# Transformer block with piecewise causal attention and a low-rank feed-forward

A Trainium2 kernel in raw Bass, and a series of changes to it. Each change is traced through the code, then its result is given.

The kernel runs a transformer block over 16 chunks of 512 tokens: layer norms, a feed-forward with a merged low-rank weight, projections, and causal attention for four heads at a time over 16 iterations. `order()` gives every engine one table of slots, and each engine walks the slots in its own program, so the slots fix only the issue order on each queue. TensorE makes scores into `score`, VectorE and ScalarE raise them into the five `rp` buffers, GpSimd and ScalarE square them, and `values` accumulates each window in one of two `y_ps` banks, with the linear part coming from `st` times `qT` and, on diagonal tiles, from `lin`. The sync engine stores results to DRAM scratch and reloads `qs`, `ks`, `vt`, `qT` and `st` for the next iteration. Counting semaphores order all cross-engine work, such as `pv_done` per tile, `y_copied` per window and 16 increments per DMA.

## The inputs

The reference program's inputs, by name, type and shape:

~~~text
L0_attn_x: float32 [4, 2048, 256]
L0_attn_W_attn: float32 [256, 768]
L0_attn_W_proj: float32 [256, 256]
L0_ffn_W: float32 [256, 256]
L0_ffn_b: float32 [256]
L0_ffn_V_r: float32 [256, 32]
L0_ffn_C: float32 [256, 32]
~~~

## The kernel

This version passes the check below. Parts that the changes do not touch are left out, as marked.

~~~python
from contextlib import ExitStack
from dataclasses import dataclass
import concourse.bass as bass
from concourse import mybir
F32 = mybir.dt.float32
BF16 = mybir.dt.bfloat16
ALU = mybir.AluOpType
ACT = mybir.ActivationFunctionType
AX = mybir.AxisListType
P = 128
BATCH, SEQ, DM = 4, 2048, 256
HEADS, HD = 16, 16
KC = DM // P
CH = 512
NB = CH // P
NCH = BATCH * SEQ // CH
CPB = SEQ // CH
QH = 4
QUADS = HEADS // QH
ITERS = BATCH * QUADS
RANK = 32
STRIP = 32
QD = QH * HD
QR = QD + 2
SPLITS = 3
PAIRS = [(0, 0), (0, 1), (0, 2), (1, 0), (1, 1), (2, 0)]
KROWS = len(PAIRS) * HD
EPS = 1e-5
SCALE = HD ** -0.5
X_INT = -100.0
SLOPE = 1.0 / X_INT
BOUND = 0.99 * -X_INT
DIVISOR = 1000.0
RISE = -SLOPE / 2
ONE = 1.0 - RISE * RISE
S_BUFS, RP_BUFS, L_BUFS = 2, 5, 5
LAG, SQUARE_LAG = 3, 1
TILES = []
# ... lines 39 to 42 left out
NT = len(TILES)
NHALF = 2 * NT
DIAG = [t for t, (c, kb, off) in enumerate(TILES) if kb >= NB * c]
FIRST = [min(t for t, x in enumerate(TILES) if x[0] == c) for c in range(CPB)]
LAST = [max(t for t, x in enumerate(TILES) if x[0] == c) for c in range(CPB)]
KEY_FIRST = [min(t for t, x in enumerate(TILES) if x[1] // NB == kc) for kc in range(CPB)]
KEY_LAST = [max(t for t, x in enumerate(TILES) if x[1] // NB == kc) for kc in range(CPB)]
OFF_DIAG = [t for t in range(NT) if t not in DIAG]
WHOLE = OFF_DIAG[3::4] + [t for t in DIAG if TILES[t][2] >= 2 * P]
def shared(T):
    return T % NT not in WHOLE
def act_raises(H):
    return shared(H // 2) and H % 2 == 1
def diag_index(T):
    return T // NT * len(DIAG) + DIAG.index(T % NT)
def diag_tile(D):
    return D // len(DIAG) * NT + DIAG[D % len(DIAG)]
def is_diag(T):
    return T % NT in DIAG
def diag_halves(H):
    return 2 * diag_index(H // 2) + H % 2 + 1
PIECES = {"z1T": 1, "z2T": 1, "z3T": 1, "qT": 2, "k": 4, "kT": 1, "state": 1, "v": 4, "ffn": 4, "out": 4, "proj": 4}
EMPTIER = {"z1T": "act", "z2T": "act", "z3T": "act", "qT": "act", "k": "act", "kT": "act", "v": "act",
           "state": "dve", "ffn": "dve", "out": "dve", "proj": "dve"}
COUNT = {"z1T": 2, "z2T": 2, "z3T": 2, "qT": 2, "k": 2, "kT": 2, "state": NB, "v": 2, "ffn": 2, "out": 2, "proj": 2}
A_FULL = {"z1T": (32, 34), "ffn": (38, 42), "z2T": (61, 63), "ln1": 8, "ln2": 45}
B_FULL = {"qT": (0, 6), "k": (8, 12), "v": (16, 20), "kT": (46, 52), "state": (48, 54, 56, 58)}
C_FULL = {"proj": (24, 28), "ln3": 32, "z3T": (65, 67), "out": (71, 75)}
A_FIRST = {"z1T": (12, 13), "ffn": (14, 18), "z2T": (34, 35), "ln1": 0, "ln2": 22}
A_EARLY = {"z1T": (12, 13), "ffn": (16, 20), "z2T": (38, 39), "ln1": 0, "ln2": 24}
B_EARLY = {"qT": (0, 2), "k": (4, 8), "kT": (14, 15), "v": (24, 28), "state": (32, 33, 34, 35)}
C_HALF = {"proj": (0, 6), "ln3": 10, "z3T": (24, 26), "out": (28, 34)}
C_LATE = {"proj": (0, 4), "ln3": 8, "z3T": (20, 21), "out": (22, 26)}
C_SHORT = {"proj": (0, 4), "ln3": 8, "z3T": (20, 21), "out": (22, 26)}
HALVES_AFTER = 28
AGGR, SCALES, ROOT, NORM, BIAS = NB, NB + 3, NB + 4, NB + 4, 2 * NB + 4
@dataclass(eq=False)
class Job:
    kind: str
    chunk: int
    i: int
    start: int
    k: int = 0
    emptied: int = 0
    @property
    def who(self):
        return EMPTIER[self.kind]
    @property
    def empty_at(self):
        return self.start + PIECES[self.kind] + (1 if self.who == "act" else -1)
class Order:
    def __init__(self):
        self.n = 0
        self.halves = {}
        self.jobs = []
        self.ln = {}
        self.places = {}
        self.next_half = 0
    def stage(self, chunk, at, table):
        for kind, starts in table.items():
            if kind.startswith("ln"):
                self.ln[kind, chunk] = at + starts
                continue
            for i, start in enumerate(starts):
                self.jobs.append(Job(kind, chunk, i, at + start))
    def put_halves(self, slots):
        for s in slots:
            assert s not in self.halves
            self.halves[s] = self.next_half
            self.next_half += 1
    def stretch(self, length, slots=()):
        self.put_halves([self.n + s for s in slots])
        at = self.n
        self.n += length
        return at
# ... lines 118 to 134 left out
    def made(self, kind, chunk, i):
        return self.place[kind, chunk, i].k + 1
    def emptied(self, kind, chunk, i):
        x = self.place[kind, chunk, i]
        return x.who, x.emptied
def spread(first, last, n):
    return [first + (last - first) * i // n for i in range(n)]
def order():
    o = Order()
    at = o.stretch(36)
    o.stage(0, at, A_FIRST)
    starts = []
    for c, length in enumerate((40, 40, 40, 44, 48)):
        at = o.stretch(length)
        o.stage(c, at, B_EARLY)
        o.stage(c + 1, at, A_EARLY)
        starts.append(at + HALVES_AFTER)
    starts[CPB] = o.n
    for c in range(CPB):
        o.put_halves(spread(starts[c], starts[c + 1], 2 * (LAST[c] + 1 - FIRST[c])))
    for n in range(1, ITERS):
        at = o.stretch(NHALF, range(NHALF))
        if n + CPB < NCH:
            o.stage(n + CPB, at, B_FULL)
        if n + CPB + 1 < NCH:
            o.stage(n + CPB + 1, at, A_FULL)
        if CPB <= n < ITERS - CPB:
# ... lines 162 to 217 left out
ORDER = order()
EARLY = CPB + 1
def build(nc, x_in, w_attn, w_proj, ffn_w, ffn_b, ffn_v, ffn_c, out):
    ctx = ExitStack()
    with ctx:
        def sb(name, shape, dt=F32):
            return ctx.enter_context(nc.sbuf_tensor(name, shape, dt))
        def ps(name, shape, dt=F32):
            return ctx.enter_context(nc.psum_tensor(name, shape, dt))
        def sem(name):
            return ctx.enter_context(nc.semaphore(name))
# ... lines 229 to 231 left out
        x1_d = nc.dram_tensor("x1_scratch", [NCH * CH, DM], F32, kind="Internal").ap()
        part_d = nc.dram_tensor("part_scratch", [NCH, P, 2, KC, SPLITS, CH], BF16, kind="Internal").ap()
        qT_d = nc.dram_tensor("qT_scratch", [NCH, KC, P, CH], F32, kind="Internal").ap()
        v_d = nc.dram_tensor("v_scratch", [NCH, P, QUADS, NB, QD], F32, kind="Internal").ap()
        st_d = nc.dram_tensor("state_scratch", [BATCH, CPB * NB + 1, QR, HEADS * STRIP], F32, kind="Internal").ap()
        y_d = nc.dram_tensor("y_scratch", [DM, NCH * CH], F32, kind="Internal").ap()
        ident = sb("ident", [P, P])
        w_ffn = sb("w_ffn", [P, KC, DM])
        w_qkv = sb("w_qkv", [P, KC, 3 * DM])
        w_out = sb("w_out", [P, KC, DM])
        bias_half = sb("bias_half", [P, DM])
        smask = sb("smask", [QR, DM])
        slope_mask = sb("slope_mask", [P, 2, P])
        rise = sb("rise", [P, 1])
        qs = sb("qs", [KROWS, QH, SEQ], BF16)
        ks = sb("ks", [KROWS, QH, SEQ], BF16)
        vt = sb("vt", [P, SEQ // P, QD])
        qT = sb("qT", [QR, SEQ])
        st = sb("st", [QR, SEQ // P, QH * STRIP])
        rp = [sb(f"rp{i}", [P, QH, CH]) for i in range(RP_BUFS)]
        lin = [sb(f"lin{i}", [P, QH, P]) for i in range(L_BUFS)]
        x_sb = sb("x_sb", [P, NB, DM])
        x1 = sb("x1", [P, NB, DM])
        z = sb("z", [P, NB, DM])
# ... lines 256 to 267 left out
        x2 = [sb(f"x2_{i}", [P, NB, DM]) for i in range(2)]
        z3 = sb("z3", [P, NB, DM])
        z3T = zT
        w_in = z3[:, 0:KC, :]
        vr_in, c_in = [rp[0][:, i, 0:KC * RANK].rearrange("p (k r) -> p k r", k=KC) for i in range(2)]
        vrT, cT = [rp[1][0:RANK, i, 0:DM] for i in range(2)]
        LNS = ("ln1", "ln2", "ln3")
        bnst = {k: sb(f"bnst_{k}", [P, NB, 6]) for k in LNS}
        mv = {k: sb(f"mv_{k}", [P, NB, 2]) for k in LNS}
        var = {k: sb(f"var_{k}", [P, NB]) for k in LNS}
        sd = {k: sb(f"sd_{k}", [P, NB]) for k in LNS}
        rstd = {k: sb(f"rstd_{k}", [P, NB]) for k in LNS}
        shift = {k: sb(f"shift_{k}", [P, NB]) for k in LNS}
        qk_max = sb("qk_max", [P, NCH, 2 * KC])
        qk_top = sb("qk_top", [P, 2 * KC])
        qk_prod = sb("qk_prod", [P, KC])
        head_bound = sb("head_bound", [1, HEADS])
        bound = sb("bound", [1, 1])
        no_low = sb("no_low", [1, 1], mybir.dt.int32)
        score = [ps(f"score{i}", [P, 2, CH]) for i in range(S_BUFS)]
        y_ps = [ps(f"y_ps{i}", [P, CH]) for i in range(2)]
        bank = [ps(f"bank{i}", [P, CH]) for i in range(2)]
        ffn_loaded = sem("ffn_loaded")
        bias_loaded = sem("bias_loaded")
        qkv_loaded = sem("qkv_loaded")
        out_loaded = sem("out_loaded")
        ident_ready = sem("ident_ready")
        filled = sem("filled")
        first_q_stored = sem("first_q_stored")
        first_k_stored = sem("first_k_stored")
        const_ready = sem("const_ready")
        setup_pe = sem("setup_pe")
        setup_act = sem("setup_act")
        st_zero = sem("st_zero")
        job_done = sem("job_done")
        emptied = {"act": sem("emptied_act"), "dve": sem("emptied_dve")}
        x_loaded = sem("x_loaded")
        x1_stored = sem("x1_stored")
        v_stored = sem("v_stored")
        qT_stored = sem("qT_stored")
        parts_stored = sem("parts_stored")
        st_stored = sem("st_stored")
        c_loaded = sem("c_loaded")
        out_stored = sem("out_stored")
        xb_ready = sem("xb_ready")
        x2b_ready = sem("x2b_ready")
        stats_done = {k: sem(f"stats_{k}") for k in LNS}
        aggr_done = {k: sem(f"aggr_{k}") for k in LNS}
        var_done = {k: sem(f"var_done_{k}") for k in LNS}
        sd_done = {k: sem(f"sd_done_{k}") for k in LNS}
        rstd_done = {k: sem(f"rstd_done_{k}") for k in LNS}
        norm_ready = {k: sem(f"norm_ready_{k}") for k in LNS}
        z_ready = {k: sem(f"z_ready_{k}") for k in LNS}
        split_step = sem("split_step")
        st_added = sem("st_added")
        k_loaded = [sem(f"k_loaded{c}") for c in range(CPB)]
        q_loaded = [sem(f"q_loaded{c}") for c in range(CPB)]
        v_loaded = [sem(f"v_loaded{c}") for c in range(CPB)]
# ... lines 326 to 347 left out
        low_stored = sem("low_stored")
        waits_met = {e.engine: sem(f"waits_met_{i}") for i, e in enumerate((nc.gpsimd, nc.sync))}
        CONSTS, FILLED = 8, 4
        LOADS = len(PAIRS)
        BASE = 16
# ... lines 353 to 362 left out
        def wait_alone(eng, signal, value):
            eng.wait_ge(signal, value)
            eng.sem_inc(waits_met[eng.engine], 1)
        def wait_emptied(eng, kind, chunk, i):
            who, value = o.emptied(kind, chunk, i)
            eng.wait_ge(emptied[who], value)
        def wait_raised(eng, H, v=1):
            who, value = o.raised[H]
            eng.wait_ge(raised[who], value - 1 + v)
        def wait_lin(eng, H, v=1):
            who, value = o.lin[H]
            eng.wait_ge(lin_done[who], value - 1 + v)
# ... lines 375 to 390 left out
        SPLIT = (1, 6, 6)
# ... lines 392 to 400 left out
        def _(sp):
# ... lines 402 to 411 left out
            def load_k(n, kc, where):
                b, g = n // QUADS, n % QUADS
                a = b * CPB + kc
                cols = slice(CH * kc, CH * kc + CH)
                for r, (_, k_part) in enumerate(PAIRS):
                    src = part_d[bass.ds(a, 1), bass.ds((g % 2) * QD, QD), 1, bass.ds(g // 2, 1), k_part, :]
                    sp.dma_start(ks[HD * r:HD * r + HD, :, cols],
                                 src.rearrange("o (u d) g t -> (o g d) u t", u=QH)).then_inc(where, 16)
            def load_v(n, kc, where):
                b, g = n // QUADS, n % QUADS
                a = b * CPB + kc
                sp.dma_start(vt[:, NB * kc:NB * kc + NB, :],
                             v_d[bass.ds(a, 1), :, bass.ds(g, 1), :, :].rearrange("o p g i d -> (o p) (g i) d")).then_inc(where, 16)
            def load_q(n, c, where):
                b, g = n // QUADS, n % QUADS
                a = b * CPB + c
                cols = slice(CH * c, CH * c + CH)
                for r, (q_part, _) in enumerate(PAIRS):
                    src = part_d[bass.ds(a, 1), bass.ds((g % 2) * QD, QD), 0, bass.ds(g // 2, 1), q_part, :]
                    sp.dma_start(qs[HD * r:HD * r + HD, :, cols],
                                 src.rearrange("o (u d) g t -> (o g d) u t", u=QH)).then_inc(where, 16)
            def load_qT(n, c, where):
                b, g = n // QUADS, n % QUADS
                a = b * CPB + c
                cols = slice(CH * c, CH * c + CH)
                sp.dma_start(qT[1:QD + 1, cols],
                             qT_d[bass.ds(a, 1), bass.ds(g // 2, 1), bass.ds((g % 2) * QD, QD), :]
                             .rearrange("o k p t -> (o k p) t")).then_inc(where, 16)
            def load_st(n, c, where):
                b, g = n // QUADS, n % QUADS
                sp.dma_start(st[:, NB * c:NB * c + NB, :],
                             st_d[bass.ds(b, 1), NB * c:NB * c + NB, :, bass.ds(g * QH * STRIP, QH * STRIP)]
                             .rearrange("o m r n -> (o r) m n")).then_inc(where, 16)
            def all_stored(chunks):
                sp.wait_ge(v_stored, chunks * 16)
                sp.wait_ge(qT_stored, chunks * 16)
                sp.wait_ge(parts_stored, chunks * 16)
                sp.wait_ge(st_stored, chunks * 16)
            def load_c(seq):
                c = seq % NCH
                b = c // CPB
                if seq < NCH:
                    last_window = (b * QUADS + QUADS - 1) * CPB + c % CPB
                    sp.wait_ge(y_stored[last_window % 2], (last_window // 2 + 1) * (16 * QH))
                    sp.wait_ge(x1_stored, (c + 1) * 16)
                if seq > 0:
                    wait_emptied(sp, "proj", seq - 1, 1)
                sp.dma_start(y_c[:], y_d[:, CH * c:CH * c + CH].rearrange("(k p) t -> p k t", p=P)).then_inc(c_loaded, 16)
                sp.dma_start(x1c[:], x1_d[CH * c:CH * c + CH, :].rearrange("(i p) d -> p i d", p=P)).then_inc(c_loaded, 16)
            def store_y(n, c):
                w = n * CPB + c
                sp.wait_ge(y_copied, w + 1)
                for h in range(QH):
                    sp.dma_start(y_d[(n % QUADS) * QD + h * HD:(n % QUADS) * QD + h * HD + HD,
                                     (n // QUADS) * SEQ + c * CH:(n // QUADS) * SEQ + c * CH + CH],
                                 y_sb[w % 2][STRIP * h:STRIP * h + HD, :]).then_inc(y_stored[w % 2], 16)
            at = {}
            def put(slot, what, *args):
                at.setdefault(slot, []).append((what, *args))
            for x in o.jobs:
# ... lines 472 to 491 left out
                    last_y = o.copy_slot[(x.chunk // CPB * QUADS + QUADS - 1) * CPB + x.chunk % CPB] if x.chunk < NCH else o.again
                    put(max(x.start - 12, last_y + 1), "c", x.chunk)
                if (x.kind, x.i) == ("out", 1):
                    put(x.empty_at + 1, "out", x.chunk)
            for n in range(ITERS):
                for c in range(CPB):
                    at.setdefault(o.copy_slot[n * CPB + c] + 1, []).insert(0, ("y", n, c))
                    if n + 1 < ITERS:
                        put(o.half_slot[2 * (n * NT + LAST[c]) + 1] + 2, "q", n + 1, c)
                        put(o.values_slot[n * NT + KEY_LAST[c]] + 1, "k", n + 1, c)
            def slot(s):
                for what, *args in at.get(s, ()):
                    if what == "x1":
                        a, = args
                        wait_emptied(sp, "ffn", a, 1)
                        if a + 1 < NCH:
                            sp.dma_start(x_sb[:], x_d[CH * (a + 1):CH * (a + 2), :].rearrange("(i p) d -> p i d", p=P)).then_inc(x_loaded, 16)
                        sp.dma_start(x1_d[CH * a:CH * a + CH, :].rearrange("(i p) d -> p i d", p=P), x1[:]).then_inc(x1_stored, 16)
                    if what == "qT":
                        b, = args
                        wait_emptied(sp, "qT", b, 1)
                        sp.dma_start(qT_d[b].rearrange("k p t -> p k t"), qkT[:, 0:KC, :]).then_inc(qT_stored, 16)
                    if what == "v":
# ... lines 515 to 531 left out
                    if what == "first q":
                        c, = args
                        cols = slice(CH * c, CH * c + CH)
                        if c == 0:
                            sp.wait_ge(filled, FILLED)
                        wait_emptied(sp, "qT", c, 0)
                        sp.dma_start(qT[1:QD + 1, cols], qkT[0:QD, 0, :]).then_inc(qT_loaded[c], 16)
                        sp.wait_ge(split_step, 12 * c + 3)
                        sp.dma_start(part_d[c, :, 0, 0], parts[:, 0, :, :]).then_inc(first_q_stored, 16)
# ... lines 541 to 552 left out
                    if what == "first st":
                        c, = args
                        sp.wait_ge(st_zero, 16 * BATCH)
                        sp.wait_ge(st_stored, (c + 1) * 16)
                        load_st(0, c, st_loaded[c])
                    if what == "q":
                        n, c = args
                        all_stored(n // QUADS * CPB + c + 1)
                        sp.wait_ge(qk_done, 2 * (2 * ((n - 1) * NT + LAST[c]) + 2))
                        sp.wait_ge(pv_done, (n - 1) * NT + FIRST[c] + 1)
                        load_q(n, c, q_loaded[c])
                        load_qT(n, c, qT_loaded[c])
                        load_st(n, c, st_loaded[c])
                    if what == "k":
                        n, c = args
                        sp.wait_ge(pv_done, (n - 1) * NT + KEY_LAST[c] + 1)
                        load_k(n, c, k_loaded[c])
                        load_v(n, c, v_loaded[c])
                    if what == "y":
                        store_y(*args)
                    if what == "c":
# ... lines 574 to 582 left out
            def correct(n):
# ... lines 584 to 589 left out
                for c in range(CPB):
# ... lines 591 to 595 left out
                    for dram, rows in strips:
                        sp.dma_start(dram, y_sb[1][rows, :]).then_inc(low_stored, 16)
                    wait_alone(sp, low_stored, (n * CPB + (c + 1)) * (16 * QH))
            lows(sp, correct, slot)
        @block.gpsimd
        def _(pool):
# ... lines 602 to 638 left out
            def add_bias(k, x, ready, chunk, i):
                if i == 0:
                    pool.wait_ge(z_ready[k], chunk + 1)
                ins = pool.tensor_tensor(x[:, i, :], x[:, i, :], bias_half[:], ALU.add)
                if i == NB - 1:
                    ins.then_inc(ready, 1)
            def mask(block, heads_in_it, fill=0.0):
                pool.affine_select(out=block, in_=block, compare_op=ALU.is_ge, fill=fill, base=0,
                                   pattern=[[0, heads_in_it], [1, P]], channel_multiplier=-1).then_inc(masked, 1)
            heads = st_new[:].rearrange("r m (h s) -> r m h s", h=HEADS)[:, :, :, 0:HD]
            def slot(s):
                H = o.halves.get(s)
                if H is not None and H % 2:
                    T = H // 2
                    off = TILES[T % NT][2]
                    buf = rp[T % RP_BUFS]
                    if is_diag(T) and shared(T):
                        wait_raised(pool, H)
                        mask(buf[:, 2:4, off:off + P], 2, -RISE)
                        wait_lin(pool, H)
                        mask(lin[diag_index(T) % L_BUFS][:, 2:4, :], 2)
                        wait_raised(pool, H - 1)
                        mask(buf[:, 0:2, off:off + P], 2)
                        pool.wait_ge(masked, o.masked[T] + 3)
                    elif is_diag(T):
                        wait_raised(pool, H)
                        mask(buf[:, :, off:off + P], QH)
                    if shared(T):
                        wait_raised(pool, H - 1)
                        half = buf[:, 0:2, off:CH]
                        pool.tensor_tensor(half, half, half, ALU.mult).then_inc(squared["pool"], 1)
                for k, chunk, step in o.steps.get(s, ()):
                    src, dst = {"ln1": (x_sb, z), "ln2": (x1, z), "ln3": (x2[chunk % 2], z3)}[k]
                    if 0 <= step - NORM < NB:
                        normalise(k, src, dst, chunk, step - NORM)
                    if 0 <= step - BIAS < NB and k != "ln2":
                        add_bias(k, src, xb_ready if k == "ln1" else x2b_ready, chunk, step - BIAS)
                for b, i, step in split_at.get(s, ()):
                    if b >= EARLY and step != 1:
                        split(pool, b, i, step)
                for x in o.empties.get(s - 1, ()):
                    if x.kind == "state":
                        b, i = x.chunk, x.i
                        wait_emptied(pool, "state", b, i)
                        if i == 0 and b > 0:
                            pool.wait_ge(st_stored, b * 16)
                        if i > 0 or b % CPB:
                            pool.wait_ge(st_added, b * NB + i)
                        add = st_add[i % 2][:].rearrange("r (h d) -> r h d", h=HEADS)
                        if i == 0 and b % CPB == 0:
                            if b == 0:
                                pool.wait_ge(st_zero, 16 * BATCH)
                            pool.tensor_copy(heads[:, 0], add).then_inc(st_added, 1)
                        else:
                            pool.tensor_tensor(heads[:, i], heads[:, (i - 1) % NB], add, ALU.add).then_inc(st_added, 1)
# ... lines 694 to 705 left out
        def _(act):
# ... lines 707 to 709 left out
            def empty_weights():
                for k in range(KC):
                    act.wait_ge(setup_pe, 2 + k)
                    nc.scalar.activation(w_ffn[:, k, :], y_ps[k][:, 0:DM], ACT.Copy, scale=0.5).then_inc(setup_act, 1)
                act.wait_ge(const_ready, CONSTS)
                act.wait_ge(filled, FILLED)
# ... lines 716 to 745 left out
            def copy_y(n, c):
                w = n * CPB + c
                act.wait_ge(pv_done, n * NT + LAST[c] + 1)
                if w >= 2:
                    act.wait_ge(y_stored[w % 2], (w // 2) * (16 * QH))
                nc.scalar.activation(y_sb[w % 2][:], y_ps[w % 2][:], ACT.Copy).then_inc(y_copied, 1)
            def slot(s):
                for x in o.empties.get(s, ()):
                    if x.who == "act":
                        empty(x)
                H = o.halves.get(s)
                if H is not None and act_raises(H):
                    T = H // 2
                    off = TILES[T % NT][2]
                    if T >= RP_BUFS:
                        act.wait_ge(pv_done, T - RP_BUFS + 1)
                    for v in range(2):
                        act.wait_ge(qk_done, 2 * H + v + 1)
                        nc.scalar.activation(rp[T % RP_BUFS][:, 2 + v, off:CH], score[H % S_BUFS][:, v, off:CH],
                                             ACT.Relu).then_inc(raised["act"], 1)
                        if is_diag(T):
                            D = diag_index(T)
                            if D >= L_BUFS:
                                act.wait_ge(pv_done, diag_tile(D - L_BUFS) + 1)
                            nc.scalar.activation(lin[D % L_BUFS][:, 2 + v, :], score[H % S_BUFS][:, v, off:off + P],
                                                 ACT.Copy, scale=SLOPE, bias=ONE).then_inc(lin_done["act"], 1)
                for T in o.squares.get(s, ()):
                    off = TILES[T % NT][2]
                    if is_diag(T):
                        act.wait_ge(masked, o.masked[T] + 1)
                    if shared(T):
                        wait_raised(act, 2 * T + 1)
                        part = rp[T % RP_BUFS][:, 2:4, off:CH]
                        nc.scalar.activation(part, part, ACT.Square, bias=rise[:]).then_inc(squared["act"], 1)
                    else:
                        wait_raised(act, 2 * T + 1)
                        whole = rp[T % RP_BUFS][:, :, off:CH]
                        nc.scalar.activation(whole, whole, ACT.Square).then_inc(squared["act"], 1)
                for b, i, step in split_at.get(s, ()):
                    if b >= EARLY and step == 1:
                        split(act, b, i, 1)
                for n, c in o.copies.get(s, ()):
                    copy_y(n, c)
                for k, chunk, step in o.steps.get(s, ()):
                    if step == ROOT:
                        act.wait_ge(var_done[k], chunk + 1)
                        nc.scalar.activation(sd[k][:], var[k][:], ACT.Sqrt).then_inc(sd_done[k], 1)
            for s in range(o.again):
                if s == o.place["z1T", 0, 0].empty_at:
                    empty_weights()
                slot(s)
            lows(act, lambda n: None, slot)
        @block.vector
        def _(dve):
            dve.sem_inc(low_added, BASE)
            nc.vector.memset(st_new[:], 0.0).then_inc(filled, 1)
            nc.vector.memset(k_sb[:], 1.0).then_inc(filled, 1)
            nc.vector.memset(qT[:], 1.0).then_inc(filled, 1)
            nc.vector.memset(y_sb[0][:], 0.0).then_inc(filled, 1)
            def aggregate(k, chunk):
                dve.wait_ge(stats_done[k], (chunk + 1) * NB)
                for i in range(NB):
                    nc.vector.bn_aggr(mv[k][:, i, :], bnst[k][:, i, :]).then_inc(aggr_done[k], 1)
                dve.wait_ge(aggr_done[k], (chunk + 1) * NB)
                nc.vector.tensor_scalar(var[k][:], mv[k][:, :, 1], EPS, None, ALU.add).then_inc(var_done[k], 1)
            def scales(k, chunk):
                dve.wait_ge(sd_done[k], chunk + 1)
                if chunk > 0:
                    dve.wait_ge(z_ready[k], chunk)
                nc.vector.reciprocal(rstd[k][:], sd[k][:]).then_inc(rstd_done[k], 1)
                dve.wait_ge(rstd_done[k], chunk + 1)
                nc.vector.scalar_tensor_tensor(shift[k][:], mv[k][:, :, 0], -1.0, rstd[k][:], ALU.mult, ALU.mult).then_inc(norm_ready[k], 1)
            def empty(x):
                kind, a, i, src = x.kind, x.chunk, x.i, bank[x.k % 2]
                done = emptied["dve"]
                two = src[:].rearrange("p (b d) -> p b d", b=2)
                dve.wait_ge(job_done, x.k + 1)
                if kind == "ffn":
                    if i == 0:
                        dve.wait_ge(xb_ready, a + 1)
                        if a > 0:
                            dve.wait_ge(x1_stored, a * 16)
                    nc.vector.tensor_tensor(x1[:, 2 * i:2 * i + 2, :], two, x_sb[:, 2 * i:2 * i + 2, :], ALU.add).then_inc(done, 1)
                if kind == "proj":
                    if i == 0:
# ... lines 831 to 833 left out
                    nc.vector.scalar_tensor_tensor(x2[a % 2][:, 2 * i:2 * i + 2, :], two, 1.0 / DIVISOR, x1c[:, 2 * i:2 * i + 2, :],
                                                   ALU.mult, ALU.add).then_inc(done, 1)
                if kind == "out":
                    if i == 0:
                        dve.wait_ge(x2b_ready, a + 1)
                    nc.vector.tensor_tensor(x2[a % 2][:, 2 * i:2 * i + 2, :], two, x2[a % 2][:, 2 * i:2 * i + 2, :], ALU.add).then_inc(done, 1)
                if kind == "state":
                    if a * NB + i >= 2:
                        dve.wait_ge(st_added, a * NB + i - 1)
                    nc.vector.tensor_tensor(st_add[i % 2][:], src[0:QR, 0:DM], smask[:], ALU.mult).then_inc(done, 1)
            def slot(s):
                for x in o.empties.get(s, ()):
                    if x.who == "dve":
                        empty(x)
                H = o.halves.get(s)
                if H is not None and not act_raises(H):
                    T, u = H // 2, H % 2
                    off = TILES[T % NT][2]
                    if u == 0 and T >= RP_BUFS:
                        dve.wait_ge(pv_done, T - RP_BUFS + 1)
                    for v in range(2):
                        dve.wait_ge(qk_done, 2 * H + v + 1)
                        nc.vector.tensor_scalar(rp[T % RP_BUFS][:, 2 * u + v, off:CH], score[H % S_BUFS][:, v, off:CH],
                                                0.0, RISE, ALU.max, ALU.add).then_inc(raised["dve"], 1)
                        if is_diag(T):
                            D = diag_index(T)
                            if u == 0 and D >= L_BUFS:
                                dve.wait_ge(pv_done, diag_tile(D - L_BUFS) + 1)
                            nc.vector.scalar_tensor_tensor(lin[D % L_BUFS][:, 2 * u + v, :], score[H % S_BUFS][:, v, off:off + P],
                                                           ONE / SLOPE, slope_mask[:, 0, :], ALU.add, ALU.mult).then_inc(lin_done["dve"], 1)
                for x in o.empties.get(s - 1, ()):
                    if x.kind in ("qT", "kT"):
                        j = x.i if x.kind == "qT" else KC + x.i
                        wait_emptied(dve, x.kind, x.chunk, x.i)
                        nc.vector.tensor_reduce(qk_max[:, x.chunk, j:j + 1], qkT[:, j, :],
                                                AX.X, ALU.max, apply_absolute_value=True).then_inc(bounded, 1)
                for b, i, step in split_at.get(s, ()):
                    if b < EARLY:
                        split(dve, b, i, step)
                for k, chunk, step in o.steps.get(s, ()):
                    x = {"ln1": x_sb, "ln2": x1, "ln3": x2[chunk % 2]}[k]
                    if step == 0:
                        if k == "ln1":
                            dve.wait_ge(x_loaded, (chunk + 1) * 16)
                        else:
                            wait_emptied(dve, "ffn" if k == "ln2" else "proj", chunk, 1)
                    if 0 <= step < NB:
                        nc.vector.bn_stats(bnst[k][:, step, :], x[:, step, :]).then_inc(stats_done[k], 1)
                    if step == AGGR:
                        aggregate(k, chunk)
                    if step == SCALES:
                        scales(k, chunk)
# ... lines 886 to 889 left out
            dve.wait_ge(bounded, NCH * 2 * KC)
            nc.vector.tensor_reduce(qk_top[:], qk_max[:].rearrange("p c g -> p g c"), AX.X, ALU.max).then_inc(bound_ready, 1)
            dve.wait_ge(bound_ready, 1)
            nc.vector.tensor_tensor(qk_prod[:], qk_top[:, 0:KC], qk_top[:, KC:2 * KC], ALU.mult).then_inc(bound_step, 1)
            dve.wait_ge(bound_transposed, 1)
            nc.vector.tensor_reduce(head_bound[:], bank[0][0:1, 0:DM].rearrange("p (h d) -> p h d", h=HEADS), AX.X, ALU.add).then_inc(bound_ready, 1)
            dve.wait_ge(bound_ready, 2)
            nc.vector.tensor_reduce(bound[:], head_bound[:], AX.X, ALU.max).then_inc(bound_ready, 1)
            dve.wait_ge(bound_ready, 3)
            nc.vector.tensor_scalar(no_low[:], bound[:], BOUND, None, ALU.is_lt).then_inc(bound_ready, 1)
            def correct(n):
                for h in range(NHALF):
# ... lines 902 to 904 left out
                    dve.wait_ge(low_scored, n * NHALF + (h + 1))
                    nc.vector.tensor_scalar(line, sc, -SLOPE, -1.0, ALU.mult, ALU.add).then_inc(low_line, 1)
                    dve.wait_ge(low_line, n * NHALF + (h + 1))
                    nc.vector.scalar_tensor_tensor(rp[1][:, 0:2, off:CH], sc, X_INT, line,
                                                   ALU.is_lt, ALU.mult).then_inc(low_ready, 1)
                    if h == 2 * LAST[c] + 1:
                        dve.wait_ge(low_summed, n * CPB + (c + 1))
                        dve.wait_ge(low_y_loaded, (n * CPB + (c + 1)) * (16 * QH))
                        nc.vector.tensor_tensor(y_sb[1][:], y_ps[0][:], y_sb[0][:], ALU.add).then_inc(low_added, 1)
            lows(dve, correct, slot)
        @block.tensor
        def _(pe):
            def mm(*args, start=True, stop=True):
                return nc.tensor.matmul(*args, start=start, stop=stop, skip_group_check=True)
            def strips(dst, w, src, start=True, stop=True):
                for j in range(0, w.shape[-1], STRIP):
                    part = slice(j, min(j + STRIP, w.shape[-1]))
                    ins = mm(dst[part], w[:, part], src, start=start, stop=stop)
                return ins
            pe.wait_ge(ident_ready, 2)
            pe.wait_ge(ffn_loaded, 16 * 3)
            for k in range(KC):
                nc.tensor.transpose(score[0][0:32, 0, P * k:P * k + P], vr_in[:, k, :], ident[:])
                ins = nc.tensor.transpose(score[0][0:32, 0, DM + P * k:DM + P * k + P], c_in[:, k, :], ident[:])
            ins.then_inc(setup_pe, 1)
            pe.wait_ge(setup_act, 2)
            for k in range(KC):
                for j in range(KC):
                    dst = y_ps[k][:, P * j:P * j + P]
                    mm(dst, w_in[:, j, P * k:P * k + P], ident[:], start=True, stop=False)
                    ins = mm(dst, vrT[:, P * k:P * k + P], cT[:, P * j:P * j + P], start=False, stop=True)
                ins.then_inc(setup_pe, 1)
            def transposes(dst, src, i):
                for blk in range(NB):
                    ins = nc.tensor.transpose(dst[:, P * blk:P * blk + P], src[:, blk, P * i:P * i + P], ident[:])
                return ins
            def job(x, piece):
# ... lines 942 to 948 left out
                if kind in ("z1T", "z2T", "z3T"):
                    name = {"z1T": "ln1", "z2T": "ln2", "z3T": "ln3"}[kind]
                    if first:
                        pe.wait_ge(z_ready[name], a + 1)
                    ins = transposes(dst, z3 if kind == "z3T" else z, i)
                if kind in ("ffn", "out", "proj", "v", "k"):
# ... lines 955 to 960 left out
                    if first and kind in ("ffn", "out"):
                        wait_emptied(pe, {"ffn": "z1T", "out": "z3T"}[kind], a, 1)
                    w = {"ffn": w_ffn, "out": w_ffn, "proj": w_out, "v": w_qkv[:, :, 2 * DM:], "k": w_qkv[:, :, DM:2 * DM]}[kind]
                    src = {"ffn": zT, "out": z3T, "proj": y_c, "v": z2T, "k": z2T}[kind]
                    blk = 2 * i + piece // 2
                    ins = strips(half, src[:, kc, P * blk:P * blk + P], w[:, kc, :], start=kc == 0, stop=kc == KC - 1)
                if kind == "qT":
                    if first and a == 0:
                        pe.wait_ge(qkv_loaded, 16)
                    if first:
                        wait_emptied(pe, "z2T", a, 1)
                    ins = strips(dst[:], w_qkv[:, kc, P * i:P * i + P], z2T[:, kc, :], start=kc == 0, stop=kc == KC - 1)
                if kind == "kT":
# ... lines 974 to 1000 left out
                                 qs[:, head, CH * c + off:CH * c + CH])
                    ins.then_inc(qk_done, 1)
            def values(T):
                n, t = T // NT, T % NT
                c, kb, off = TILES[t]
                w = n * CPB + c
                y = y_ps[w % 2]
                if t == KEY_FIRST[kb // NB]:
                    pe.wait_ge(v_loaded[kb // NB], (n + 1) * 16)
                if t == FIRST[c]:
                    pe.wait_ge(qT_loaded[c], (n + 1) * 16)
                    pe.wait_ge(st_loaded[c], (n + 1) * 16)
                    if w >= 2:
                        pe.wait_ge(y_copied, w - 1)
                    for m in range(NB):
                        strips(y[:, P * m:P * m + P], st[:, NB * c + m, :], qT[:, CH * c + P * m:CH * c + P * m + P],
                               start=m == 0, stop=False)
                if t in DIAG:
                    wait_lin(pe, 2 * T)
                    wait_lin(pe, 2 * T + 1)
                    if shared(T):
                        pe.wait_ge(masked, o.masked[T] + 2)
                for who, value in o.squared[T].items():
                    if value:
                        pe.wait_ge(squared[who], value)
                for head in range(QH):
                    ins = mm(y[STRIP * head:STRIP * head + HD, off:CH], vt[:, kb, HD * head:HD * head + HD],
                             rp[T % RP_BUFS][:, head, off:CH], start=False, stop=t == LAST[c])
                if t in DIAG:
                    for head in range(QH):
                        ins = mm(y[STRIP * head:STRIP * head + HD, off:off + P], vt[:, kb, HD * head:HD * head + HD],
                                 lin[diag_index(T) % L_BUFS][:, head, :], start=False, stop=t == LAST[c])
                ins.then_inc(pv_done, 1)
            def slot(s):
                if s in o.halves:
                    score_half(o.halves[s])
                if s in o.values:
                    values(o.values[s])
                for x, piece in o.pieces.get(s, ()):
                    job(x, piece)
            for s in range(o.again):
                slot(s)
            pe.wait_ge(bound_step, 1)
            for who in ("act", "dve"):
                pe.wait_ge(emptied[who], sum(x.who == who and x.chunk < NCH for x in o.jobs))
            for g in range(KC):
                ins = nc.tensor.transpose(bank[0][0:1, P * g:P * g + P], qk_prod[:, g:g + 1], ident[:])
# ... lines 1048 to 1070 left out
_INS = ['L0_attn_x', 'L0_attn_W_attn', 'L0_attn_W_proj', 'L0_ffn_W', 'L0_ffn_b', 'L0_ffn_V_r', 'L0_ffn_C']
_OUTS = [((BATCH, SEQ, DM), 'float32')]
def kernel(**inputs):
# ... lines 1074 to 1079 left out
    for name in _INS:
        a = _np.ascontiguousarray(inputs[name])
        arrays[f"in_{name}_dram"] = a
        args.append(nc.dram_tensor(f"in_{name}_dram", a.shape, _mybir.dt.from_np(a.dtype), kind="ExternalInput").ap())
    for i, (shape, dtype) in enumerate(_OUTS):
        dt = _mybir.dt.from_np(_np.dtype(dtype))
        args.append(nc.dram_tensor(f"out_{i}_dram", shape, dt, kind="ExternalOutput").ap())
# ... lines 1087 to 1090 left out
~~~

## The check

Each version is built for the chip and then run in the instruction-level simulator with its race detector on. The run must end, and the outputs must be finite and agree with the reference within bounds. A version can fail by a data race (a PSUM bank conflict among them), a semaphore race, a deadlock, NaN or inf, wrong values, a read of memory that it has not written, or a refusal by the build. The simulator fills memory that was never written with NaN and refuses most reads of bytes that still belong to an earlier tile.

## Change 1, to the kernel above

~~~diff
--- before.py
+++ after.py
@@ -498,6 +498,7 @@
                     at.setdefault(o.copy_slot[n * CPB + c] + 1, []).insert(0, ("y", n, c))
                     if n + 1 < ITERS:
                         put(o.half_slot[2 * (n * NT + LAST[c]) + 1] + 2, "q", n + 1, c)
+                        put(o.values_slot[n * NT + LAST[c]] + 1, "st", n + 1, c)
                         put(o.values_slot[n * NT + KEY_LAST[c]] + 1, "k", n + 1, c)
             def slot(s):
                 for what, *args in at.get(s, ()):
@@ -559,8 +560,10 @@
                         n, c = args
                         all_stored(n // QUADS * CPB + c + 1)
                         sp.wait_ge(qk_done, 2 * (2 * ((n - 1) * NT + LAST[c]) + 2))
-                        sp.wait_ge(pv_done, (n - 1) * NT + FIRST[c] + 1)
                         load_q(n, c, q_loaded[c])
+                    if what == "st":
+                        n, c = args
+                        sp.wait_ge(pv_done, (n - 1) * NT + LAST[c] + 1)
                         load_qT(n, c, qT_loaded[c])
                         load_st(n, c, st_loaded[c])
                     if what == "k":
~~~

The change moves the `qT` and `st` reloads out of the "q" entry into a new "st" entry, placed after the `LAST[c]` values slot and waiting on `pv_done` for that tile. Two things are to be checked: whether each "st" entry follows its own "q" entry's `all_stored` waits, and whether `sp` reaches it without waiting on work that itself needs `qT_loaded` or `st_loaded`.

The "q" entry for `(n + 1, c)` goes to `o.half_slot[2 * (n * NT + LAST[c]) + 1] + 2`, and the "st" entry goes to `o.values_slot[n * NT + LAST[c]] + 1`. Values use both raised halves of their tile and trail them, with `LAG` at 3, where one slot is enough; on an equal slot `put` appends "q" first. `sp` therefore passes `all_stored`, with its waits on `qT_stored` and `st_stored`, before it issues these loads.

The entry for iteration n waits for `pv_done` at `(n - 1) * NT + LAST[c] + 1`. The tiles up to that count need `qT_loaded[c]` and `st_loaded[c]` only at `n * 16`, from entries earlier on `sp`. The count `(n + 1) * 16` is first needed at `FIRST[c]` of iteration n, a later tile. `store_y` already makes `sp` wait for that `pv_done` count through `y_copied`.

The only reads of `st` and `qT` in the printed lines are the `strips` at `FIRST[c]`. Matmuls complete in program order, as the Trainium skill's TensorE page states, so the later `LAST[c]` count covers them. `load_q` keeps its `qk_done` wait.

Verdict: it passes the check.

Result: the version passed the check.

## Change 2, on top of change 1

~~~diff
--- before.py
+++ after.py
@@ -74,8 +74,9 @@
 C_HALF = {"proj": (0, 6), "ln3": 10, "z3T": (24, 26), "out": (28, 34)}
 C_LATE = {"proj": (0, 4), "ln3": 8, "z3T": (20, 21), "out": (22, 26)}
 C_SHORT = {"proj": (0, 4), "ln3": 8, "z3T": (20, 21), "out": (22, 26)}
-HALVES_AFTER = 28
-AGGR, SCALES, ROOT, NORM, BIAS = NB, NB + 3, NB + 4, NB + 4, 2 * NB + 4
+HALVES_AFTER = (28, 28, 28, 28)
+LENGTHS = (36, 40, 40, 40, 44, 48)
+AGGR, SCALES, ROOT, NORM, BIAS = NB, NB + 4, NB + 2, NB + 5, 2 * NB + 5
 @dataclass(eq=False)
 class Job:
     kind: str
@@ -141,15 +142,16 @@
     return [first + (last - first) * i // n for i in range(n)]
 def order():
     o = Order()
-    at = o.stretch(36)
+    at = o.stretch(LENGTHS[0])
     o.stage(0, at, A_FIRST)
     starts = []
-    for c, length in enumerate((40, 40, 40, 44, 48)):
+    for c, length in enumerate(LENGTHS[1:]):
         at = o.stretch(length)
         o.stage(c, at, B_EARLY)
         o.stage(c + 1, at, A_EARLY)
-        starts.append(at + HALVES_AFTER)
-    starts[CPB] = o.n
+        if c < CPB:
+            starts.append(at + HALVES_AFTER[c])
+    starts.append(o.n)
     for c in range(CPB):
         o.put_halves(spread(starts[c], starts[c + 1], 2 * (LAST[c] + 1 - FIRST[c])))
     for n in range(1, ITERS):
@@ -243,6 +245,7 @@
         smask = sb("smask", [QR, DM])
         slope_mask = sb("slope_mask", [P, 2, P])
         rise = sb("rise", [P, 1])
+        eps = sb("eps", [P, 1])
         qs = sb("qs", [KROWS, QH, SEQ], BF16)
         ks = sb("ks", [KROWS, QH, SEQ], BF16)
         vt = sb("vt", [P, SEQ // P, QD])
@@ -274,7 +277,6 @@
         LNS = ("ln1", "ln2", "ln3")
         bnst = {k: sb(f"bnst_{k}", [P, NB, 6]) for k in LNS}
         mv = {k: sb(f"mv_{k}", [P, NB, 2]) for k in LNS}
-        var = {k: sb(f"var_{k}", [P, NB]) for k in LNS}
         sd = {k: sb(f"sd_{k}", [P, NB]) for k in LNS}
         rstd = {k: sb(f"rstd_{k}", [P, NB]) for k in LNS}
         shift = {k: sb(f"shift_{k}", [P, NB]) for k in LNS}
@@ -293,6 +295,7 @@
         out_loaded = sem("out_loaded")
         ident_ready = sem("ident_ready")
         filled = sem("filled")
+        y_cleared = sem("y_cleared")
         first_q_stored = sem("first_q_stored")
         first_k_stored = sem("first_k_stored")
         const_ready = sem("const_ready")
@@ -313,7 +316,6 @@
         x2b_ready = sem("x2b_ready")
         stats_done = {k: sem(f"stats_{k}") for k in LNS}
         aggr_done = {k: sem(f"aggr_{k}") for k in LNS}
-        var_done = {k: sem(f"var_done_{k}") for k in LNS}
         sd_done = {k: sem(f"sd_done_{k}") for k in LNS}
         rstd_done = {k: sem(f"rstd_done_{k}") for k in LNS}
         norm_ready = {k: sem(f"norm_ready_{k}") for k in LNS}
@@ -791,8 +793,8 @@
                     copy_y(n, c)
                 for k, chunk, step in o.steps.get(s, ()):
                     if step == ROOT:
-                        act.wait_ge(var_done[k], chunk + 1)
-                        nc.scalar.activation(sd[k][:], var[k][:], ACT.Sqrt).then_inc(sd_done[k], 1)
+                        act.wait_ge(aggr_done[k], (chunk + 1) * NB)
+                        nc.scalar.activation(sd[k][:], mv[k][:, :, 1], ACT.Sqrt, bias=eps[:]).then_inc(sd_done[k], 1)
             for s in range(o.again):
                 if s == o.place["z1T", 0, 0].empty_at:
                     empty_weights()
@@ -801,20 +803,21 @@
         @block.vector
         def _(dve):
             dve.sem_inc(low_added, BASE)
+            nc.vector.memset(eps[:], EPS)
+            for k in range(KC):
+                nc.vector.memset(y_ps[k][:], 0.0).then_inc(y_cleared, 1)
             nc.vector.memset(st_new[:], 0.0).then_inc(filled, 1)
             nc.vector.memset(k_sb[:], 1.0).then_inc(filled, 1)
             nc.vector.memset(qT[:], 1.0).then_inc(filled, 1)
             nc.vector.memset(y_sb[0][:], 0.0).then_inc(filled, 1)
             def aggregate(k, chunk):
                 dve.wait_ge(stats_done[k], (chunk + 1) * NB)
+                if chunk > 0:
+                    dve.wait_ge(z_ready[k], chunk)
                 for i in range(NB):
                     nc.vector.bn_aggr(mv[k][:, i, :], bnst[k][:, i, :]).then_inc(aggr_done[k], 1)
-                dve.wait_ge(aggr_done[k], (chunk + 1) * NB)
-                nc.vector.tensor_scalar(var[k][:], mv[k][:, :, 1], EPS, None, ALU.add).then_inc(var_done[k], 1)
             def scales(k, chunk):
                 dve.wait_ge(sd_done[k], chunk + 1)
-                if chunk > 0:
-                    dve.wait_ge(z_ready[k], chunk)
                 nc.vector.reciprocal(rstd[k][:], sd[k][:]).then_inc(rstd_done[k], 1)
                 dve.wait_ge(rstd_done[k], chunk + 1)
                 nc.vector.scalar_tensor_tensor(shift[k][:], mv[k][:, :, 0], -1.0, rstd[k][:], ALU.mult, ALU.mult).then_inc(norm_ready[k], 1)
@@ -931,6 +934,7 @@
                 ins = nc.tensor.transpose(score[0][0:32, 0, DM + P * k:DM + P * k + P], c_in[:, k, :], ident[:])
             ins.then_inc(setup_pe, 1)
             pe.wait_ge(setup_act, 2)
+            pe.wait_ge(y_cleared, KC)
             for k in range(KC):
                 for j in range(KC):
                     dst = y_ps[k][:, P * j:P * j + P]
~~~

The change drops `var`, adding epsilon through a bias tile `eps` in the ScalarE square root, moves the `z_ready` wait into `aggregate`, clears `y_ps`, and parameterises the schedule. Two things are to be checked: whether the `aggr_done` wait orders the `eps` memset before ScalarE's read, and whether the moved `z_ready` wait protects `mv`, `sd`, `rstd` and `shift` without a cycle among engines.

`nc.vector.memset(eps[:], EPS)` heads VectorE's work and carries no increment. ScalarE reads `eps` behind `act.wait_ge(aggr_done[k], (chunk + 1) * NB)`, at least 4 increments, all made by `bn_aggr` instructions behind the memset on VectorE's queue. The Trainium skill's PSUM page calls that queue strict FIFO, and six other memsets and a `stats_done` wait stand between, so the tile is filled first.

The steps now rise with the data: `AGGR` 4 on VectorE, `ROOT` 6 on ScalarE, `SCALES` 8 on VectorE, `NORM` 9 on GpSimd. Before a chunk's `bn_aggr`, VectorE has passed the previous chunk's `sd_done` wait, so ScalarE has finished with `mv`, and the old `shift` and `reciprocal`, earlier on its own queue, are covered by the moved `z_ready` wait, since GpSimd's normalise waits for `norm_ready`, which `shift` raises. ScalarE overwrites `sd` only after the new `aggr_done` count. `rstd` and `shift` are written in `scales`, still behind the moved `z_ready` wait. That wait needs only the previous chunk's steps 9 to 12, from an earlier stage, so no circle forms.

`shift` reads `mv` after `sd_done`, which implies `aggr_done`. The two `y_cleared` increments meet the wait for `KC`, 2.

Verdict: it passes the check.

Result: the version passed the check.

## Change 3, on top of change 2

~~~diff
--- before.py
+++ after.py
@@ -1014,14 +1014,8 @@
                 y = y_ps[w % 2]
                 if t == KEY_FIRST[kb // NB]:
                     pe.wait_ge(v_loaded[kb // NB], (n + 1) * 16)
-                if t == FIRST[c]:
-                    pe.wait_ge(qT_loaded[c], (n + 1) * 16)
-                    pe.wait_ge(st_loaded[c], (n + 1) * 16)
-                    if w >= 2:
-                        pe.wait_ge(y_copied, w - 1)
-                    for m in range(NB):
-                        strips(y[:, P * m:P * m + P], st[:, NB * c + m, :], qT[:, CH * c + P * m:CH * c + P * m + P],
-                               start=m == 0, stop=False)
+                if t == FIRST[c] and w >= 2:
+                    pe.wait_ge(y_copied, w - 1)
                 if t in DIAG:
                     wait_lin(pe, 2 * T)
                     wait_lin(pe, 2 * T + 1)
@@ -1032,11 +1026,19 @@
                         pe.wait_ge(squared[who], value)
                 for head in range(QH):
                     ins = mm(y[STRIP * head:STRIP * head + HD, off:CH], vt[:, kb, HD * head:HD * head + HD],
-                             rp[T % RP_BUFS][:, head, off:CH], start=False, stop=t == LAST[c])
+                             rp[T % RP_BUFS][:, head, off:CH], start=t == FIRST[c], stop=False)
                 if t in DIAG:
                     for head in range(QH):
                         ins = mm(y[STRIP * head:STRIP * head + HD, off:off + P], vt[:, kb, HD * head:HD * head + HD],
-                                 lin[diag_index(T) % L_BUFS][:, head, :], start=False, stop=t == LAST[c])
+                                 lin[diag_index(T) % L_BUFS][:, head, :], start=False, stop=False)
+                if t == LAST[c]:
+                    pe.wait_ge(qT_loaded[c], (n + 1) * 16)
+                    pe.wait_ge(st_loaded[c], (n + 1) * 16)
+                    for m in range(NB):
+                        for head in range(QH):
+                            ins = mm(y[STRIP * head:STRIP * head + HD, P * m:P * m + P],
+                                     st[:, NB * c + m, STRIP * head:STRIP * head + HD],
+                                     qT[:, CH * c + P * m:CH * c + P * m + P], start=False, stop=m == NB - 1)
                 ins.then_inc(pv_done, 1)
             def slot(s):
                 if s in o.halves:
~~~

The change moves the `st`-by-`qT` matmuls in `values` from the first tile to the last, per head, and lets the first value matmuls open the accumulation. Two things are to be checked: whether each head's `start` at `FIRST[c]` covers all `CH` columns and clears no other head's bits, and whether `st` and `qT` are reloaded only after the `LAST[c]` reads.

The opening matmuls write `y[STRIP * head:STRIP * head + HD, off:CH]`: 16 rows from partition 0, 32, 64 or 96, one quadrant per head. `y_ps` is `[P, CH]` in fp32, 2048 bytes per partition, one bank. By the Trainium skill's PSUM page, such a start clears the bits of the whole bank on the quadrants written, whatever columns it covers. Each head thus opens all 512 columns and touches no other head. Later matmuls overwrite where a bit is clear and add elsewhere, and the state matmuls cover every column in four blocks of `P`.

`copy_y` also reads rows 16 to 31 of each quadrant, which no window writes now. The memsets filled both banks before TensorE's setup matmuls, so those rows are finite, and `store_y` takes only `HD` rows.

At `LAST[c]` the final state matmul carries the `pv_done` increment, and matmuls complete in program order. The "st" entry waits for `(n - 1) * NT + LAST[c] + 1`, so every read of `st` and `qT` precedes the reload. TensorE's load waits only move later on its queue, and each reload's own wait is on the previous iteration's `pv_done`.

Verdict: it passes the check.

Result: the version passed the check.
